# A change to a kernel

A Trainium2 kernel in raw Bass. Each change is traced through the code before it is run; then its result is given, and at the end why.

## The inputs

The reference program's inputs, by name, type and shape:

~~~text
x: float32 [16, 64, 128]
ctx_1024: float32 [16, 1601, 128]
mask_BxS2_bk0: bool [16, 1601]
L0_xattn_Wq: float32 [128, 1024]
L0_xattn_Wkv: float32 [128, 2048]
L0_xattn_Wo: float32 [1024, 128]
L0_xattn_ln1_w: float32 [128]
L0_xattn_ln1_b: float32 [128]
L0_xattn_ln2_w: float32 [128]
L0_xattn_ln2_b: float32 [128]
L0_attn_norm_w: float32 [128]
L0_attn_norm_b: float32 [128]
L0_attn_W_in: float32 [128, 256]
L0_attn_W_gate: float32 [128, 256]
L0_attn_W_dt: float32 [256, 256]
L0_attn_b_dt: float32 [256]
L0_attn_W_B: float32 [256, 16]
L0_attn_W_C: float32 [256, 16]
L0_attn_A_log: float32 [256, 16]
L0_attn_W_out: float32 [256, 128]
L0_ffn_g1: float32 [128]
L0_ffn_g2: float32 [128]
L0_ffn_Wq: float32 [128, 128]
L0_ffn_Wkc: float32 [32, 128]
L0_ffn_Wvc: float32 [32, 128]
L0_ffn_Wo: float32 [128, 128]
L0_ffn_Wr: float32 [8, 128]
L0_ffn_expert_bias: float32 [8]
L0_ffn_sW1: float32 [128, 128]
L0_ffn_sW2: float32 [128, 128]
L0_ffn_sW3: float32 [128, 128]
L0_ffn_eW1: float32 [8, 128, 128]
L0_ffn_eW2: float32 [8, 128, 128]
L0_ffn_eW3: float32 [8, 128, 128]
L1_xattn_g1: float32 [128]
L1_xattn_b1: float32 [128]
L1_xattn_g2: float32 [128]
L1_xattn_b2: float32 [128]
L1_xattn_Wq: float32 [128, 1024]
L1_xattn_Wkv: float32 [128, 2048]
L1_xattn_Wout: float32 [1024, 128]
L1_attn_in_proj_w: float32 [512, 128]
L1_attn_conv_w: float32 [256, 1, 4]
L1_attn_conv_b: float32 [256]
L1_attn_A_log: float32 [4]
L1_attn_dt_w: float32 [4, 256]
L1_attn_dt_b: float32 [4]
L1_attn_B_w: float32 [256, 256]
L1_attn_C_w: float32 [256, 256]
L1_attn_D: float32 [4]
L1_attn_ln_w: float32 [256]
L1_attn_ln_b: float32 [256]
L1_attn_out_proj_w: float32 [128, 256]
L1_ffn_w_gate: float32 [352, 128]
L1_ffn_w_up: float32 [352, 128]
L1_ffn_w_down: float32 [128, 352]
~~~

## The kernel

This version passes the check below. Parts that the changes do not touch are left out, as marked.

~~~python
from contextlib import ExitStack
import numpy as np
import concourse.bass as bass
from concourse import mybir
F32 = mybir.dt.float32
F16 = mybir.dt.float16
BF16 = mybir.dt.bfloat16
U8 = mybir.dt.uint8
U32 = mybir.dt.uint32
I32 = mybir.dt.int32
ALU = mybir.AluOpType
ACT = mybir.ActivationFunctionType
AX = mybir.AxisListType
P = 128
B, L, D = 16, 64, 128
# ... lines 16 to 18 left out
S = 1601
# ... lines 20 to 22 left out
H, DH = 16, 64
INNER = H * DH
# ... lines 25 to 37 left out
class Steps:
    def __init__(self, eng, sem, base=0):
        self.eng, self.sem, self.base, self.n = eng, sem, base, 0
    def mark(self, ins):
        self.n += 1
        return ins.then_inc(self.sem, 1)
    def wait(self):
        self.eng.wait_ge(self.sem, self.base + self.n)
    def link(self, ins):
        self.mark(ins)
        self.wait()
# ... lines 49 to 77 left out
def keep_clock(pe, bank, ident, n):
    for _ in range(n):
        pe.matmul(bank[:, 0:P], ident[:, :], ident[:, :], start=True, stop=True)
def constants(nc, glob, name):
    ident, fold = glob["ident"], glob["fold"]
    made = glob["sem"](f"{name}_made")
    with nc.Block() as block:
        @block.gpsimd
        def _(pool):
            pool.memset(ident[:, :], 0.0).then_inc(made, 1)
            pool.wait_ge(made, 1)
            pool.affine_select(out=ident[:, :], in_=ident[:, :], compare_op=ALU.not_equal, fill=1.0, base=0,
                               pattern=[[-1, P]], channel_multiplier=1).then_inc(made, 1)
            pool.wait_ge(made, 2)
            pool.affine_select(out=fold[:, :], in_=ident[:, :], compare_op=ALU.not_equal, fill=-1.0, base=-(P - 1),
# ... lines 93 to 98 stand in the diff
    with ExitStack() as st:
        def sb(n, shape, dt=F32):
            return st.enter_context(nc.sbuf_tensor(f"{name}_{n}", shape, dt))
        def sem(n):
            return glob["sem"](f"{name}_{n}")
        psum = st.enter_context(nc.psum_tensor(f"{name}_psum", [P, 8, 512], F32))
# ... lines 105 to 107 left out
        qk_hi, qk_lo = ([sb(f"qk_{part}{s}", [P, H, D], F16) for s in range(2)] for part in ("hi", "lo"))
        vo_both = sb("vo_both", [P, 2, H * (D + 1)])
        vo_c, vo_l = (vo_both[:, k, :].rearrange("p (h d) -> p h d", d=D + 1) for k in range(2))
        vec = loaded["vec"] if loaded else sb("vec", [P, 4])
        w1, b1, w2, b2 = (vec[:, k:k + 1] for k in range(4))
# ... lines 113 to 124 left out
        prep_ready, prep_act, front_normal = sem("prep_ready"), sem("prep_act"), sem("front_normal")
# ... lines 126 to 150 left out
        def kept(n):
            return kept_rows[bass.ds(n, 1), :, :, :, :].rearrange("o p s j d -> (o p) s j d")
        def load_x(sp, n, par):
            sp.dma_start(x_both[par][:, :, :, :], kept(n)).then_inc(x_kept[par], 16)
# ... lines 155 to 163 left out
        def store_x(sp, n):
            wait_alone(sp, x16_ready, n + 1)
            sp.dma_start(kept(n), x16[:, :, :, :]).then_inc(x_stored, 16)
            wait_alone(sp, x_stored, 16 * (n + 1))
        def store_high(sp):
            sp.wait_ge(x_hi_ready, 1)
            sp.dma_start(kept(0)[:, 0, :, :], x16[:, 0, :, :]).then_inc(high_stored, 16)
            sp.wait_ge(high_stored, 16)
        def store_low(sp):
            sp.wait_ge(x16_ready, 1)
            sp.dma_start(kept(0)[:, 1, :, :], x16[:, 1, :, :]).then_inc(x_stored, 16)
# ... lines 175 to 188 left out
        def context_stats(v, wait, n, par, i, part):
# ... lines 190 to 200 left out
            elif part == AGGR:
                if not (isinstance(n, int) and n == 0):
                    wait(v, xt_ready, n)
                wait(v, norm_steps, steps.base + steps.n)
# ... lines 205 to 207 left out
                steps.wait()
                steps.mark(v.scalar_tensor_tensor(xmean[:, :], xd[:, :], -0.5, even, ALU.mult, ALU.add))
                steps.mark(v.scalar_tensor_tensor(xd2[:, :], xd[:, :], 0.25, xd[:, :], ALU.mult, ALU.mult))
                steps.wait()
                steps.mark(v.scalar_tensor_tensor(xvar[:, :], xm2[:, :], 1.0 / D, xd2[:, :], ALU.mult, ALU.add))
            else:
                steps.wait()
# ... lines 215 to 234 left out
        def context_guess(v, wait, n):
            steps = Steps(v, norm_steps, n * NORM_STEPS)
            steps.n = NORM_STEPS - GUESS
            wait(v, norm_steps, steps.base + steps.n)
            for k in range(GUESS):
                if k:
                    steps.wait()
                steps.mark(rsqrt_step(v, k, xr[:, :], xrv[:, :], xrt[:, :]))
# ... lines 243 to 262 left out
        def context_normal(pool, wait, n, par):
            if not (isinstance(n, int) and n == 0):
                pool.wait_ge(x16_ready, n)
            wait(pool, norm_steps, (n + 1) * NORM_STEPS)
# ... lines 267 to 272 left out
        with ExitStack() as pre:
            def tmp(n, shape, dt=F32):
                return pre.enter_context(nc.sbuf_tensor(f"{name}_{n}", shape, dt))
            if loaded:
# ... lines 277 to 284 stand in the diff
            lat, latx = tmp("lat", [P, NT, D]), tmp("latx", [P, NT, D])
            lnT = tmp("lnT", [P, TOK])
            K_C, K_L, V_C, V_L, WQ_T, LAT, LATX, QK = range(8)
            VO = QK + 4
            N_PREP = VO + 4
# ... lines 290 to 298 stand in the diff
                    eng.wait_ge(lnT_ready, 1)
                elif n == LATX:
# ... lines 301 to 309 left out
            def copy_of(n, made):
                if isinstance(made, tuple):
                    return heads_of(*made), by_heads(n)
                return made[:, :, :].rearrange("p g d -> p (g d)"), slot_of(n)
            with nc.Block() as block:
                @block.sync
                def _(sp):
                    q, kv, o = w_dram["Wq"], w_dram["Wkv"], w_dram["Wo"]
                    if not loaded:
                        for k, n in enumerate(("w1", "b1", "w2", "b2")):
                            sp.dma_start(vec[:, k:k + 1], w_dram[n].rearrange("(d o) -> d o", o=1)).then_inc(vec_in, 16)
                        sp.dma_start(Wkv[:, 0:INNER], kv[:, 0:INNER]).then_inc(k_in, 16)
                        sp.dma_start(Wkv[:, INNER:2 * INNER], kv[:, INNER:2 * INNER]).then_inc(v_in, 16)
                    if not masked:
                        load_raw(sp, 0, 0, 0)
                    if not loaded:
                        sp.dma_start(Wq[:, :], q).then_inc(q_in, 16)
                        sp.dma_start(Wo[:, :, :], o.rearrange("(g p) d -> p g d", p=P)).then_inc(o_in, 16)
# ... lines 328 to 340 left out
                def _(pe):
                    def item(n, parts, by_pairs=False):
# ... lines 343 to 345 left out
                        for k, (fn, a, b) in enumerate(parts):
# ... lines 347 to 350 left out
                        ins.then_inc(prep_ready, 1)
                    def turned(n, src):
                        item(n, [(1, src[:, g * P:(g + 1) * P], ident[:, :]) for g in range(8)])
                    def heads(n, left, right, at):
                        parts = []
                        for h in range(at, at + 8):
                            r = slice(DH * (h % 2), DH * (h % 2) + DH)
                            parts.append((0, left[r, h // 2, :], right[r, h // 2, :]))
# ... lines 359 to 365 stand in the diff
                    if not loaded:
                        pe.wait_ge(q_in, 16)
                    turned(WQ_T, Wq)
                    pe.wait_ge(lat_ready, 1)
                    item(LAT, [(1, lat[:, t, :], ident[:, :]) for t in range(NT)])
                    pe.wait_ge(lat_ready, 2)
                    item(LATX, [(1, latx[:, t, :], ident[:, :]) for t in range(NT)])
                    for k, (m, right) in enumerate(((K_C, kT_c), (K_L, kT_l))):
                        read(pe, WQ_T)
                        read(pe, m)
                        for at in range(2):
                            heads(QK + 2 * k + at, WqT, right, 8 * at)
                    if not loaded:
                        pe.wait_ge(o_in, 16)
                    for k, (m, left) in enumerate(((V_C, vT_c), (V_L, vT_l))):
                        read(pe, m)
                        for at in range(2):
                            heads(VO + 2 * k + at, left, Wo, 8 * at)
                    read(pe, N_PREP - 4)
# ... lines 385 to 400 stand in the diff
                                act.wait_ge(lnT_ready, 1)
                                act.activation(lnT_hi[:, :], lnT[:, :], ACT.Copy).then_inc(lnT_hi_ready, 1)
# ... lines 403 to 418 left out
                        halves(pool, 0)
                @block.vector
# ... lines 421 to 430 stand in the diff
                        folds()
                    else:
                        v.wait_ge(glob["x_in"], 16)
                    for t in range(NT):
                        steps.mark(v.bn_stats(stats[:, t, :], xres[:, t, :]))
                    steps.wait()
                    for t in range(NT):
                        steps.mark(v.bn_aggr(mv[:, t, :], stats[:, t, :]))
                    if loaded:
                        steps.wait()
# ... lines 441 to 444 left out
                    for t in range(NT):
                        steps.mark(v.tensor_scalar(lat[:, t, :], xres[:, t, :], mv[:, t, 0:1], r2[:, t:t + 1], ALU.subtract, ALU.mult))
                    steps.wait()
                    v.tensor_copy(latx[:, :, 0:D - 1], lat[:, :, 0:D - 1]).then_inc(lat_ready, 1)
                    v.memset(latx[:, :, D - 1:D], 1.0).then_inc(lat_ready, 1)
                    if not masked:
# ... lines 451 to 455 left out
                        rsqrt_step(v, RSQRT_STEPS - 1, xr[:, :], xrv[:, :], xrt[:, :]).then_inc(root_steps, ROOT_STEPS)
                        v.wait_ge(root_steps, ROOT_STEPS)
# ... lines 458 to 464 stand in the diff
                    for n in halved:
                        k = halved[n] - 1
# ... lines 467 to 476 left out
def twice_normal(v, steps, mv, roots, rt, rv, eps2):
    var = mv[:, :, 1:2].rearrange("p t o -> p (t o)")
    steps.mark(v.tensor_scalar(rv[:, 1, :], var, 1.0 + eps2, LN_EPS * eps2, ALU.mult, ALU.add))
    steps.link(v.tensor_scalar(rv[:, 0, :], var, LN_EPS, None, ALU.add))
    rsqrt(v, steps, *(x[:, :, :].rearrange("p k t -> p (k t)") for x in (roots, rv, rt)))
def attention_loop(nc, glob, name, st, sb, sem, psum, held, mask_dram, context_stats, context_normal):
    ident, xres = glob["ident"], glob["xres"]
    lnT_hi, lnT_lo, latT_hi, latT_lo, lat_hi, lat_lo, qk_hi, qk_lo, vo_both, vo_c, vo_l = (
        held[k] for k in ("lnT_hi", "lnT_lo", "latT_hi", "latT_lo", "lat_hi", "lat_lo", "qk_hi", "qk_lo", "vo_both", "vo_c", "vo_l"))
    masked = mask_dram is not None
    KW = KT * P
    NC_ = HL // P
# ... lines 489 to 491 left out
    x_kept, xT_front, xT_back, xT_low = (held[k] for k in ("x_kept", "xT_front", "xT_back", "xT_low"))
    load_x, load_xT_front, load_xT_rest, xt_ready = (held[k] for k in ("load_x", "load_xT_front", "load_xT_rest", "xt_ready"))
    if not masked:
        load_raw, store_x, store_low, halves = held["load_raw"], held["store_x"], held["store_low"], held["halves"]
        context_mean, context_guess = held["context_mean"], held["context_guess"]
    x_hi, x_lo = ([held["x_both"][k][:, s, :, :] for k in range(2)] for s in range(2))
    xT_hi, xT_lo = ([held["xT_both"][k][:, s, :] for k in range(2)] for s in range(2))
# ... lines 499 to 505 left out
    sum_c, sum_l = sb("sum_c", [P, H, 2, L]), sb("sum_l", [P, H, 2, L])
    halved_sums = vo_both[:, :, :].rearrange("p k d -> p (k d)").bitcast(F16)
    sum16 = {k: [halved_sums[:, (2 * n + part) * 2 * HL:(2 * n + part + 1) * 2 * HL].rearrange("p (h a l) -> p h a l", a=2, l=L)
                 for part in range(2)] for n, k in enumerate("cl")}
# ... lines 510 to 515 left out
    shift, shift_rows = sb("shift", [NC_, 2, P]), sb("shift_rows", [NC_, 2, 2, P], F16)
# ... lines 517 to 556 left out
    def items(par, first, last, pre=False):
        todo = []
        if pre or (par == 1 and not last):
            todo += [("q", k) for k in range(Q_ITEMS)]
        if pre or not (last and par == 1):
            todo += [("max", k) for k in MAX_ORDER] + [("turn", 0)]
        double = max(0, len(todo) + LEAD[par] + sum(PAUSE[par]) - TURN_BY)
        paused = ("q", Q_ITEMS - 1)
        if not pre and par == 0 and not first:
            todo += [("out", k) for k in range(OUT_ITEMS)]
        out, u = {}, 1 + LEAD[par]
        for item in todo:
            out.setdefault(u, []).append(item)
            if item[0] == "max" and double and len(out[u]) == 1 and item[1] % 4 == 0:
                double -= 1
            else:
                u += 1 + {paused: PAUSE[par][0], ("max", 2 * NC_ - 1): PAUSE[par][1], ("out", 0): 1, ("out", 1): 1}.get(item, 0)
        if not pre:
            out[LAST] = [("lat", 0)]
        return out
# ... lines 577 to 602 left out
        def ready(self, item, bank=1):
            return 2 * (base_items(self.i, self.par, self.first, 0) + self.index[item]) + 1 + bank
        def free(self, item, bank=1):
# ... lines 606 to 611 left out
        def ready(self, item, bank=1):
# ... lines 613 to 630 left out
    def wait_alone(eng, sem, value):
        if not isinstance(value, int):
            value = eng.to_reg(value)
        eng.wait_ge(held["prep_done"], 1)
# ... lines 635 to 659 left out
    with nc.Block() as block:
        @block.sync
        def _(sp):
# ... lines 663 to 673 left out
            def before(at):
# ... lines 675 to 679 left out
                for x in (held["lat_hi"], held["lat_lo"]):
                    for k in range(2):
                        here, there = (slice(L * q, L * q + L) for q in (k, 1 - k))
                        sp.dma_start(x[there, 1, :, :], x[here, 0, :, :]).then_inc(held["lat_crossed"], 16)
# ... lines 684 to 863 left out
        def _(act):
            def parts(at, item):
# ... lines 866 to 870 left out
                for bank in range(2):
# ... lines 872 to 875 left out
                    act.activation(high, src, ACT.Copy, scale=Q_UNIT).then_inc(hi_ready, 1)
# ... lines 877 to 887 left out
            def latents_sums(done, par):
                act.wait_ge(pv_done, done)
                for k in range(2):
                    act.activation(sum_l[:, 8 * k:8 * k + 8, par, :], aux[:, k * HALF:(k + 1) * HALF].rearrange("p (h l) -> p h l", l=L),
                                   ACT.Copy).then_inc(aux_free, 1)
# ... lines 893 to 896 left out
            def body(at):
# ... lines 898 to 908 left out
                act.activation(sum_c[:, 0:8, at.par, :], acc[0].rearrange("p (h l) -> p h l", l=L), ACT.Copy).then_inc(sum_out, 1)
            every(act, before, body)
            for k, (part, src, hs) in enumerate(LAST_SUMS):
                act.wait_ge(pv_done, B * STEPS - (2, 1, 0, 0)[k])
                act.activation(sum16[part][0][:, hs, 1, :], src, ACT.Copy).then_inc(last_high, 1)
        @block.gpsimd
        def _(pool):
# ... lines 916 to 941 left out
            def mask_col(n, par, i, exps=None):
# ... lines 943 to 945 left out
                pool.wait_ge(held["prep_done"], 1)
                pool.tensor_scalar(bcol[par][:, 0:CT], mcol[par][:, 0:CT], **add_mask)
                pool.tensor_scalar(bcol[par][0:TAIL, CT:KT], mcol[par][0:TAIL, CT:KT], **add_mask).then_inc(bcol_ready, 1)
            def pair(i):
                pool.wait_ge(held["lat_crossed"], 4 * 16)
# ... lines 951 to 1014 left out
        def _(v):
# ... lines 1016 to 1024 left out
            def consume(at, item):
# ... lines 1026 to 1056 left out
                elif kind == "turn":
# ... lines 1058 to 1063 left out
                    v.tensor_tensor(shift[:, :, :], shift[:, :, :], turned, ALU.subtract).then_inc(aux_free, 2)
                    v.wait_ge(aux_free, at.free(item))
                    v.tensor_tensor(shift_rows[:, :, 1, :], shift[:, :, :], shift_rows[:, :, 0, :], ALU.subtract).then_inc(shift_ready, 1)
# ... lines 1067 to 1069 left out
            def project(a, at, ready, pair):
# ... lines 1071 to 1079 left out
                steps.wait()
# ... lines 1081 to 1121 left out
            for k, (part, src, hs) in enumerate(LAST_SUMS):
# ... lines 1123 to 1140 left out
            steps.mark(v.tensor_tensor(tile, tile, prod[:, 0:1, :], ALU.add))
def normal_stats(v, steps, src, stats, mv):
    for t in range(src.shape[1]):
        steps.mark(v.bn_stats(stats[:, t, :], src[:, t, :]))
    steps.wait()
# ... lines 1146 to 1152 stand in the diff
    WIDE = DI + 2 * N
    HALVES = 2
    CW = TOK // HALVES
    with ExitStack() as st:
        def sb(n, shape, dt=F32):
            return st.enter_context(nc.sbuf_tensor(f"{name}_{n}", shape, dt))
        def sem(n):
            return glob["sem"](f"{name}_{n}")
        psum = st.enter_context(nc.psum_tensor(f"{name}_psum", [P, 8, 512], F32))
        slot = [psum[:, 2 * k:2 * k + 2, :].rearrange("p a b -> p (a b)") for k in range(4)]
        vec, b_dt = sb("vec", [P, 2]), sb("b_dt", [P, KH])
        W_in, W_gate, W_out = sb("W_in", [P, DI]), sb("W_gate", [P, DI]), sb("W_out", [P, KH, D])
        W_rest, W_inT, W_fold = sb("W_rest", [P, KH, WIDE]), sb("W_inT", [P, DI]), sb("W_fold", [P, WIDE])
        A = sb("A", [P, KH, N])
# ... lines 1167 to 1172 left out
        pick, bc = sb("pick", [2 * N, N, P]), sb("bc", [2 * N, TOK])
        bc_dram = glob["bc_dram"]
        c_row = [sb(f"c_row{q}", [P, TOK]) for q in range(2)]
        state = [[sb(f"state{q}{k}", [P, TOK]) for k in range(KH)] for q in range(2)]
        read = [[sb(f"read{q}{k}", [P, TOK]) for k in range(KH)] for q in range(2)]
# ... lines 1178 to 1183 stand in the diff
        z_made, dtz_ready, gate_made, gate_copied, gate_ready = (sem(n) for n in ("z_made", "dtz_ready", "gate_made", "gate_copied", "gate_ready"))
        pick_ready, A_ready, c_out = sem("pick_ready"), sem("A_ready"), sem("c_out")
        c_in = [sem(f"c_in{q}") for q in range(2)]
# ... lines 1187 to 1205 left out
        def states(body):
            for s in range(N):
                body(Of(s))
        with nc.Block() as block:
            @block.sync
            def _(sp):
# ... lines 1212 to 1214 left out
                sp.dma_start(W_rest[:, :, DI:DI + N], w["W_B"].rearrange("(k p) m -> p k m", p=P)).then_inc(rest_in, 16)
                sp.dma_start(W_rest[:, :, DI + N:WIDE], w["W_C"].rearrange("(k p) m -> p k m", p=P)).then_inc(rest_in, 16)
                for k, n in enumerate(("norm_w", "norm_b")):
                    sp.dma_start(vec[:, k:k + 1], w[n].rearrange("(d o) -> d o", o=1)).then_inc(vec_in, 16)
                sp.dma_start(b_dt[:, :], w["b_dt"].rearrange("(k p) -> p k", p=P), allow_slow_non_contiguous=True).then_inc(vec_in, 16)
                sp.dma_start(W_gate[:, :], w["W_gate"]).then_inc(late_in, 16)
                sp.dma_start(W_out[:, :, :], w["W_out"].rearrange("(k p) m -> p k m", p=P)).then_inc(late_in, 16)
                sp.wait_ge(bc_ready, 1)
# ... lines 1223 to 1228 stand in the diff
                        if s:
# ... lines 1230 to 1235 stand in the diff
                for t in range(NT):
                    ins = pool.tensor_scalar(u[:, t, :], xres[:, t, :], mv[:, t, 0:1], r1[:, t:t + 1], ALU.subtract, ALU.mult)
                ins.then_inc(norm_ready, 1)
                pool.wait_ge(norm_ready, NT + 1)
                pool.tensor_tensor(xres[:, :, :], xres[:, :, :], u[:, :, :], ALU.add).then_inc(res_ready, 1)
                def body(o):
                    if o.q == 1 and o.s + 1 < N:
# ... lines 1243 to 1254 left out
            def _(pe):
                def product(dst, parts, made):
                    for c in range(HALVES):
                        for n, (a, b) in enumerate(parts):
                            ins = pe.matmul(dst[:, half(c)], a, b[:, half(c)], start=n == 0, stop=n == len(parts) - 1)
                    ins.then_inc(made, 1)
                keep_clock(pe, slot[1], ident, 8)
# ... lines 1262 to 1274 left out
                keep_clock(pe, slot[1], ident, 5)
# ... lines 1276 to 1319 left out
            def _(act):
                act.activation(pick[:, :, :], ident[0:2 * N, 0:N].unsqueeze(2).to_broadcast([2 * N, N, P]), ACT.Copy).then_inc(pick_ready, 1)
                act.wait_ge(in_turned, 1)
                act.activation(W_inT[:, :], slot[2][:, 0:DI], ACT.Copy).then_inc(inT_ready, 1)
# ... lines 1324 to 1326 left out
                act.activation(W_fold[:, :], slot[3][:, 0:WIDE], ACT.Copy).then_inc(fold_ready, 1)
                act.wait_ge(vec_in, 48)
                act.wait_ge(turned, 1)
                act.activation(xnT[:, :], slot[0], ACT.Identity, scale=vec[:, 0:1], bias=vec[:, 1:2]).then_inc(xnT_ready, 1)
# ... lines 1331 to 1334 left out
                act.activation(bc[:, :], slot[3][0:2 * N, :], ACT.Copy).then_inc(bc_ready, 1)
# ... lines 1336 to 1340 left out
                def body(o):
# ... lines 1342 to 1348 left out
                    if o.first:
                        for k in range(KH):
                            act.wait_ge(gate_made, k + 1)
                            act.activation(gate[k][:, :], slot[k], ACT.Copy).then_inc(gate_copied, 1)
# ... lines 1353 to 1357 left out
            def _(v):
# ... lines 1359 to 1393 left out
                v.wait_ge(state_ready, N * KH * HALVES)
                v.wait_ge(gate_ready, KH)
                for c in range(HALVES):
                    for k in range(KH):
                        v.wait_ge(summed, (N - 1) * KH + k + 1)
                        v.tensor_tensor(drive[k][:, half(c)], y[k][:, half(c)], gate[k][:, half(c)], ALU.mult).then_inc(gated, 1)
                v.wait_ge(res_ready, 1)
                res = xres[:, :, :].rearrange("p t d -> p (t d)")
                for c in range(HALVES):
# ... lines 1403 to 1409 stand in the diff
    NW = 4 + 3 * (1 + NE)
    GT = 4
    GROUPS = NT // GT
    WR = DK + NE
    WT_ITEMS = [range(0, UP)] + [range(k, min(k + 8, NW)) for k in range(UP, NW, 8)]
    with ExitStack() as st:
        def sb(n, shape, dt=F32):
            return st.enter_context(nc.sbuf_tensor(f"{name}_{n}", shape, dt))
        def sem(n):
            return glob["sem"](f"{name}_{n}")
        psum = st.enter_context(nc.psum_tensor(f"{name}_psum", [P, 8, 512], F32))
        slot = [psum[:, 2 * k:2 * k + 2, :].rearrange("p a b -> p (a b)") for k in range(4)]
        W, WT = sb("W", [P, NW, D]), sb("WT", [P, NW, D])
        W_hi, W_lo = (sb(n, [P, NW - UP, D], F16) for n in ("W_hi", "W_lo"))
        vec, bias_r = sb("vec", [P, 2]), sb("bias_r", [P, NE])
# ... lines 1425 to 1451 left out
        pT_ready_v = sem("pT_ready_v")
        (xf_ready, xf_turned, lg_made, lg_read, rw_less, rw_exp, top_less, top_exp, comb_ready) = (
# ... lines 1454 to 1460 stand in the diff
        W_hi_ready, W_lo_ready, xf_hi_ready, xf_lo_ready, hid_hi_ready, hid_lo_ready = (
            sem(n) for n in ("W_hi_ready", "W_lo_ready", "xf_hi_ready", "xf_lo_ready", "hid_hi_ready", "hid_lo_ready"))
        def scores(g):
            return psum[:, 0:NH, g * GT * L:(g + 1) * GT * L].rearrange("p h (t c) -> p t h c", c=L)
        with nc.Block() as block:
            @block.sync
            def _(sp):
                for k, n in enumerate(("g1", "g2")):
                    sp.dma_start(vec[:, k:k + 1], w[n].rearrange("(d o) -> d o", o=1)).then_inc(gains_in, 16)
                sp.dma_start(W[:, Q, :], w["Wq"]).then_inc(heads_in, 16)
# ... lines 1471 to 1474 left out
                sp.dma_start(W[:, O, :], w["Wo"]).then_inc(heads_in, 16)
                for at, s, e, loaded in ((UP, "sW1", "eW1", up_in), (GATED, "sW3", "eW3", gated_in), (DOWN, "sW2", "eW2", down_in)):
# ... lines 1477 to 1491 stand in the diff
                    ins = pool.tensor_scalar(u[:, t, :], xres[:, t, :], mv[:, t, 0:1], r1[:, t:t + 1], ALU.subtract, ALU.mult)
                ins.then_inc(u_ready, 1)
# ... lines 1494 to 1509 left out
            def _(pe):
                def product(dst, lhs, rhs, made):
# ... lines 1512 to 1514 left out
                    ins.then_inc(made, 1)
                def weights(n, dst):
                    for k, j in enumerate(WT_ITEMS[n]):
# ... lines 1518 to 1530 stand in the diff
                product(slot[2], WT[:, Q, :], nxT, q_made)
                product(slot[3], WT[:, K4, :], nxT, k_made)
                keep_clock(pe, slot[0], ident, 5)
                pe.wait_ge(q_ready, 1)
                pe.wait_ge(k_ready, 1)
# ... lines 1536 to 1548 left out
                for n in range(1, len(WT_ITEMS)):
# ... lines 1550 to 1554 left out
                    weights(n, slot[2 + n % 2])
# ... lines 1556 to 1601 left out
                def expert(dst, at, made):
# ... lines 1603 to 1612 left out
                    ins.then_inc(made, 1)
# ... lines 1614 to 1639 left out
            def _(act):
                def weights(n, src):
                    items = WT_ITEMS[n]
                    act.wait_ge(wt_made, n + 1)
                    if n == 0:
                        act.activation(WT[:, 0:VR, :].rearrange("p j d -> p (j d)"), src[:, 0:VR * P], ACT.Copy)
                        act.activation(WT[:, VR, 0:WR], src[:, VR * P:VR * P + WR], ACT.Copy)
                        act.activation(WT[:, O, :], src[:, O * P:(O + 1) * P], ACT.Copy).then_inc(wt_ready, 1)
                    else:
                        act.activation(WT[:, items[0]:items[-1] + 1, :].rearrange("p j d -> p (j d)"), src[:, 0:len(items) * P], ACT.Copy).then_inc(wt_ready, 1)
# ... lines 1650 to 1655 stand in the diff
                weights(0, slot[0])
                act.wait_ge(q_made, 1)
                act.activation(qT[:, :], slot[2], ACT.Copy).then_inc(q_ready, 1)
                act.wait_ge(v_made, 1)
                act.activation(vals[:, :, :, :].rearrange("p t b d -> p (t b d)"), slot[2][:, 0:2 * NT * DK], ACT.Copy).then_inc(v_ready, 1)
                exps(0)
                weights(1, slot[3])
                exps(1)
                for n in range(2, len(WT_ITEMS)):
                    weights(n, slot[2 + n % 2])
                act.wait_ge(pT_made, 1)
                act.activation(probsT[0][:, :, :, :].rearrange("p t k c -> p (t k c)"), slot[0], ACT.Copy).then_inc(pT_ready, 1)
                for g in range(GROUPS):
                    act.wait_ge(ho_made, g + 1)
                    act.activation(heads_outT[g][:, :], psum[:, 4 + g, :], ACT.Copy).then_inc(ho_ready, 1)
                for g in range(GROUPS):
                    act.wait_ge(u_turned, g + 1)
                    act.activation(xfT[:, g * GT * P:(g + 1) * GT * P], slot[0][:, g * GT * P:(g + 1) * GT * P], ACT.Copy, scale=vec[:, 1:2]).then_inc(uT_ready, 1)
# ... lines 1674 to 1676 left out
                for c in range(2):
                    act.activation(xf_hi[:, 512 * c:512 * c + 512], psum[:, 6 + c, :], ACT.Copy, scale=vec[:, 1:2]).then_inc(xf_hi_ready, 1)
# ... lines 1679 to 1681 left out
                def high(e):
# ... lines 1683 to 1685 left out
                    act.activation(hid_hi[e % HIDDEN][:, :], hid[e % HIDDEN][:, :], ACT.Copy).then_inc(hid_hi_ready, 1)
# ... lines 1687 to 1698 left out
            def _(v):
# ... lines 1700 to 1768 left out
                steps.wait()
# ... lines 1770 to 1778 left out
                steps.wait()
# ... lines 1780 to 1789 left out
                steps.wait()
# ... lines 1791 to 1800 left out
def three_parts(v, steps, src, parts, rest, high, ready):
# ... lines 1802 to 1805 left out
    steps.wait()
    for g in (1, 2):
        r = slice(32 * g, 32 * g + 32)
        ins = steps.mark(v.tensor_copy(parts[r, :], rest[r, :]))
    steps.wait()
# ... lines 1811 to 1813 left out
def state_space_block(nc, glob, w, w_next):
    name, ident, xres = "ssd", glob["ident"], glob["xres"]
# ... lines 1816 to 1821 left out
    with ExitStack() as st:
        def sb(n, shape, dt=F32):
            return st.enter_context(nc.sbuf_tensor(f"{name}_{n}", shape, dt))
        def sem(n):
            return glob["sem"](f"{name}_{n}")
        psum = st.enter_context(nc.psum_tensor(f"{name}_psum", [P, 8, 512], F32))
        slot = [psum[:, 2 * k:2 * k + 2, :].rearrange("p a b -> p (a b)") for k in range(4)]
# ... lines 1829 to 1832 left out
        until, after, unseen = sb("until", [P, P]), sb("after", [P, P]), sb("unseen", [P, P])
# ... lines 1834 to 1851 left out
        next_in, zeroed, wq_ready, wq_turned = (sem(n) for n in ("next_in", "zeroed", "wq_ready", "wq_turned"))
# ... lines 1853 to 1867 left out
        with nc.Block() as block:
            @block.sync
            def _(sp):
# ... lines 1871 to 1882 left out
                for k, n in enumerate(("w_gate", "w_up")):
                    at = k * FT * D
                    sp.dma_start(Wall[:, at:at + (FT - 1) * D].rearrange("p (t d) -> p t d", d=D),
                                 w_next[n][0:(FT - 1) * P, :].rearrange("(t p) d -> p t d", p=P)).then_inc(next_in, 16)
                    sp.dma_start(Wall[0:FREST, at + (FT - 1) * D:at + FT * D], w_next[n][(FT - 1) * P:FI, :]).then_inc(next_in, 16)
                sp.dma_start(Wall[:, DOWN:DOWN + FI], w_next["w_down"]).then_inc(next_in, 16)
# ... lines 1889 to 1908 left out
            def _(pe):
# ... lines 1910 to 1923 left out
                def product(dst, parts, made):
# ... lines 1925 to 1928 left out
                    ins.then_inc(made, 1)
# ... lines 1930 to 2019 left out
            def _(act):
# ... lines 2021 to 2023 left out
                act.activation(WT[:, 0:6, :].rearrange("p j d -> p (j d)"), slot[0][:, 0:6 * P], ACT.Copy).then_inc(wt_ready, 1)
                act.activation(dtwT[:, :, :].rearrange("p k h -> p (k h)"), slot[0][:, 6 * P:6 * P + KH * NH], ACT.Copy).then_inc(wt_ready, 1)
                act.wait_ge(turned, 1)
                act.activation(uT[:, :], slot[2], ACT.Copy).then_inc(uT_ready, 1)
# ... lines 2028 to 2034 left out
                act.activation(bT[0][:, :], slot[3], ACT.Copy).then_inc(bc_ready_a, 1)
                act.wait_ge(c_made, 1)
                act.activation(cT[0][:, :], slot[1], ACT.Copy).then_inc(bc_ready_a, 1)
# ... lines 2038 to 2041 left out
                for g in range(2):
                    act.wait_ge(xtok_made, g + 1)
                    act.activation(xtok[:, 4 * g:4 * g + 4, :, :].rearrange("p t h c -> p (t h c)"), slot[g], ACT.Copy).then_inc(xtok_ready, 1)
# ... lines 2045 to 2059 left out
            def _(v):
# ... lines 2061 to 2080 left out
                v.wait_ge(next_in, 16 * 5)
# ... lines 2082 to 2142 left out
def quantize_front(v, steps, x, big, xn, scale, rinv):
    shape = list(x.shape)
    steps.link(v.tensor_reduce(scale, x, AX.X, ALU.max, apply_absolute_value=True))
# ... lines 2146 to 2158 left out
def fp4_block(nc, glob, out):
    name, ident, xres = "fp4", glob["ident"], glob["xres"]
# ... lines 2161 to 2166 left out
    with ExitStack() as st:
        def sb(n, shape, dt=F32):
            return st.enter_context(nc.sbuf_tensor(f"{name}_{n}", shape, dt))
        def sem(n):
            return glob["sem"](f"{name}_{n}")
        psum = st.enter_context(nc.psum_tensor(f"{name}_psum", [P, 8, 512], F32))
        slot = [psum[:, 2 * k:2 * k + 2, :].rearrange("p a b -> p (a b)") for k in range(4)]
# ... lines 2174 to 2190 left out
        with nc.Block() as block:
# ... lines 2192 to 2256 left out
            def _(act):
                def turned(g):
                    act.wait_ge(u_turned, g + 1)
                    act.activation(uT[g][:, :], psum[:, 4 + g, :], ACT.Copy).then_inc(uT_ready, 1)
# ... lines 2261 to 2268 left out
                for t in range(NT):
# ... lines 2270 to 2273 left out
                    act.activation(hT[t % 2][0:FREST, FT - 1, :], psum[0:FREST, 4 + t % 2, (FT - 1) * P:FT * P], ACT.Copy).then_inc(hT_ready, 1)
            @block.vector
            def _(v):
# ... lines 2277 to 2286 left out
                for g in range(UG):
                    for t in range(g * UT, (g + 1) * UT):
                        steps.mark(v.tensor_scalar(u[:, t, :], xres[:, t, :], mv[:, t, 0:1], r1[:, t:t + 1], ALU.subtract, ALU.mult))
                    steps.wait()
# ... lines 2291 to 2314 left out
def perceiver(nc, ins, out):
    with ExitStack() as ctx:
        taken = []
        glob = {"sem": lambda n: taken.append(nc.alloc_semaphore(n)) or taken[-1]}
        for n, shape in (("ident", [P, P]), ("fold", [P, P]), ("xres", [P, NT, D])):
            glob[n] = ctx.enter_context(nc.sbuf_tensor(n, shape, F32))
        xres = glob["xres"]
        glob["bc_dram"] = nc.dram_tensor("ssm_bc_rows", (32, TOK), F32, kind="Internal").ap()
        glob["kept_rows"] = nc.dram_tensor("context_rows", (B, P, 2, KT, D), F16, kind="Internal").ap()
        x_in = glob["sem"]("x_in")
        def weights(prefix):
            return {n[len(prefix):]: a for n, a in ins.items() if n.startswith(prefix)}
        def end_stage():
            nc.clear_and_free_semaphores(taken)
            nc.all_engine_barrier()
            taken.clear()
# ... lines 2331 to 2335 left out
        constants(nc, glob, "const")
        w = weights("L0_xattn_")
# ... lines 2338 to 2350 stand in the diff
        for n, shape in (("gateT", [P, FI]), ("upT", [P, FI]), ("downT", [P, FT, D])):
            glob[n] = ctx.enter_context(nc.sbuf_tensor(f"fp_{n}", shape, F32))
        state_space_block(nc, glob, weights("L1_attn_"), weights("L1_ffn_"))
        end_stage()
        fp4_block(nc, glob, out)
        end_stage()
def kernel(**inputs):
# ... lines 2358 to 2360 left out
    arrays, ins = {}, {}
    for name, a in inputs.items():
        a = np.ascontiguousarray(a)
        arrays[f"in_{name}"] = a
        ins[name] = nc.dram_tensor(f"in_{name}", a.shape, mybir.dt.from_np(a.dtype), kind="ExternalInput").ap()
# ... lines 2366 to 2369 left out
~~~

## The check

Each version is built for the chip and then run in the instruction-level simulator with its race detector on. The run must end, and the outputs must be finite and agree with the reference within bounds. A version can fail by a data race, a semaphore race, a deadlock, NaN or inf, wrong values, a read of memory that it has not written, or a refusal by the build. The simulator fills memory that was never written with NaN and refuses most reads of bytes that still belong to an earlier tile. The race detector takes semaphore waits and drains, with what follows from them, as order. Queue order serves between TensorE's matmuls and transposes, except in the row-tile case below; on another engine it does not order a compute instruction's write after an earlier compute instruction's read, whatever the distance. It also counts as data races, when nothing orders them, two engines on one PSUM bank and 32-partition quadrant, reads included; two matmuls from different row tiles of one tiling mode into one bank and quadrant; and two Pool instructions in which different Q7 cores both read or both write the same 16 partitions, the cores being counted from each operand's start partition. A wait on an engine's compute instruction covers its earlier compute instructions. Most reads of SBUF or PSUM bytes last written under another tensor's name are refused, padding included.

## Change 1, to the kernel above

~~~diff
--- before.py
+++ after.py
@@ -93,6 +93,7 @@
                                pattern=[[0, P]], channel_multiplier=1).then_inc(made, 1)
             pool.wait_ge(made, 3)
 ATTENTION_WEIGHTS = {"vec": [P, 4], "Wq": [P, INNER], "Wkv": [P, 2 * INNER], "Wo": [P, H // 2, D]}
+FOLDED_KEYS = {"F1": [P, D], "F2": [P, D], "kT_c": [P, H // 2, D], "kT_l": [P, H // 2, D]}
 def cross_attention(nc, glob, name, ctx_dram, mask_dram, w_dram, loaded=None):
     masked = mask_dram is not None
     ident, fold, xres = glob["ident"], glob["fold"], glob["xres"]
@@ -277,8 +278,8 @@
                 Wq, Wkv, Wo = (loaded[n] for n in ("Wq", "Wkv", "Wo"))
             else:
                 Wq, Wkv, Wo = (tmp(n, shape) for n, shape in ATTENTION_WEIGHTS.items() if n != "vec")
-            F1, F2 = tmp("F1", [P, D]), tmp("F2", [P, D])
-            WqT, kT_c, kT_l, vT_c, vT_l = (tmp(n, [P, H // 2, D]) for n in ("WqT", "kT_c", "kT_l", "vT_c", "vT_l"))
+            F1, F2, kT_c, kT_l = (loaded[n] if loaded else tmp(n, shape) for n, shape in FOLDED_KEYS.items())
+            WqT, vT_c, vT_l = (tmp(n, [P, H // 2, D]) for n in ("WqT", "vT_c", "vT_l"))
             stats, mv = tmp("stats", [P, NT, 6]), tmp("mv", [P, NT, 2])
             roots, rt, rv = (tmp(n, [P, 2, NT]) for n in ("roots", "rt", "rv"))
             r2 = roots[:, 1, :]
@@ -290,9 +291,14 @@
             by_act = {K_C: kT_c, K_L: kT_l, V_C: vT_c, V_L: vT_l, WQ_T: WqT,
                       VO: (vo_c, 0), VO + 1: (vo_c, 8), VO + 2: (vo_l, 0), VO + 3: (vo_l, 8)}
             halved = {QK + k: k + 1 for k in range(4)}
+            folded = (K_C, K_L) if loaded else ()
             def act_count(n):
-                return sum(k <= n for k in by_act)
+                return sum(k <= n and k not in folded for k in by_act)
+            def made(n):
+                return n + 1 - len(folded)
             def read(eng, n):
+                if n in folded:
+                    return
                 if n in by_act:
                     eng.wait_ge(prep_act, act_count(n))
                 elif n == LAT:
@@ -359,7 +365,7 @@
                         item(n, parts, True)
                     keep_clock(pe, slot_psum[3], ident, 4 if loaded else 10)
                     pe.wait_ge(fold_ready, 1)
-                    for n, f, o in ((K_C, F1, 0), (K_L, F2, 0), (V_C, F1, INNER), (V_L, F2, INNER)):
+                    for n, f, o in ((K_C, F1, 0), (K_L, F2, 0), (V_C, F1, INNER), (V_L, F2, INNER))[len(folded):]:
                         if not loaded:
                             pe.wait_ge(v_in if o else k_in, 16)
                         item(n, [(0, Wkv[:, o + g * P:o + (g + 1) * P], f[:, :]) for g in range(8)])
@@ -385,16 +391,16 @@
                     keep_clock(pe, slot_of(N_PREP), ident, 4)
                 @block.scalar
                 def _(act):
-                    for n in range(N_PREP):
+                    for n in range(len(folded), N_PREP):
                         if n in by_act:
-                            act.wait_ge(prep_ready, n + 1)
+                            act.wait_ge(prep_ready, made(n))
                             out, src = copy_of(n, by_act[n])
                             act.activation(out, src, ACT.Copy).then_inc(prep_act, 1)
                         elif n == LATX:
-                            act.wait_ge(prep_ready, n + 1)
+                            act.wait_ge(prep_ready, made(n))
                             act.activation(latT_hi[:, :], slot_of(n), ACT.Copy).then_inc(latT_hi_ready, 1)
                         elif n in halved:
-                            act.wait_ge(prep_ready, n + 1)
+                            act.wait_ge(prep_ready, made(n))
                             k = halved[n] - 1
                             act.activation(heads_of(qk_hi[k // 2], 8 * (k % 2)), by_heads(n), ACT.Copy).then_inc(qk_hi_ready, 1)
                             if k == 1:
@@ -421,10 +427,11 @@
                 def _(v):
                     steps = Steps(v, dve_steps)
                     def folds():
-                        for f, w, b in ((F1, w1, b1), (F2, w2, b2)):
+                        for f, w, b in () if loaded else ((F1, w1, b1), (F2, w2, b2)):
                             steps.link(v.tensor_scalar(f[:, :], fold[:, :], w, None, ALU.mult))
-                            ins = steps.mark(v.tensor_copy(f[:, D - 1:D], b))
-                        steps.wait()
+                            steps.mark(v.tensor_copy(f[:, D - 1:D], b))
+                        if not loaded:
+                            steps.wait()
                         v.tensor_copy(vo_c[:, :, D:D + 1], ident[:, D - 1:D].unsqueeze(1).to_broadcast([P, H, 1]))
                         v.tensor_copy(vo_l[:, :, D:D + 1], ident[:, D - 1:D].unsqueeze(1).to_broadcast([P, H, 1])).then_inc(fold_ready, 1)
                     if loaded:
@@ -458,7 +465,7 @@
                         for j in range(FRONT):
                             ins = normal_tile(v, j, 0)
                         ins.then_inc(front_normal, 1)
-                    v.wait_ge(prep_ready, LAT + 1)
+                    v.wait_ge(prep_ready, made(LAT))
                     v.tensor_scalar(lnT[:, :], slot_of(LAT), w2, b2, ALU.mult, ALU.add).then_inc(lnT_ready, 1)
                     v.wait_ge(latT_hi_ready, 1)
                     v.tensor_tensor(latT_lo[:, :], slot_of(LATX), latT_hi[:, :], ALU.subtract).then_inc(latT_lo_ready, 1)
@@ -1146,7 +1153,7 @@
     for t in range(src.shape[1]):
         steps.mark(v.bn_aggr(mv[:, t, :], stats[:, t, :]))
     steps.wait()
-def selective_scan(nc, glob, w):
+def selective_scan(nc, glob, w, w_next, ahead):
     name, ident, xres = "ssm", glob["ident"], glob["xres"]
     DI, N = 256, 16
     KH = DI // P
@@ -1178,6 +1185,7 @@
         drive = [sb(f"drive{k}", [P, TOK]) for k in range(KH)]
         b_wide, drive_p = sb("b_wide", [P, TOK]), sb("drive_p", [P, TOK])
         in_in, A_in, rest_in, vec_in, late_in = (sem(n) for n in ("in_in", "A_in", "rest_in", "vec_in", "late_in"))
+        next_in = sem("next_in")
         steps_v, norm_ready, turned, xnT_ready = (sem(n) for n in ("steps_v", "norm_ready", "turned", "xnT_ready"))
         in_turned, inT_ready, fold_made, fold_ready = (sem(n) for n in ("in_turned", "inT_ready", "fold_made", "fold_ready"))
         dt_made, dt_exp, dt_ln, dt_ready, bc_made, bc_ready = (sem(n) for n in ("dt_made", "dt_exp", "dt_ln", "dt_ready", "bc_made", "bc_ready"))
@@ -1223,6 +1231,12 @@
                 sp.dma_start(bc_dram, bc[:, :]).then_inc(c_out, 16)
                 sp.wait_ge(c_out, 16)
                 for s in range(N):
+                    if s == N // 2:
+                        for k, n in enumerate(("w1", "b1", "w2", "b2")):
+                            sp.dma_start(ahead["vec"][:, k:k + 1], w_next[n].rearrange("(d o) -> d o", o=1)).then_inc(next_in, 16)
+                        sp.dma_start(ahead["Wkv"][:, :], w_next["Wkv"]).then_inc(next_in, 16)
+                        sp.dma_start(ahead["Wq"][:, :], w_next["Wq"]).then_inc(next_in, 16)
+                        sp.dma_start(ahead["Wo"][:, :, :], w_next["Wo"].rearrange("(g p) d -> p g d", p=P)).then_inc(next_in, 16)
                     if s > 1:
                         sp.wait_ge(read_ready, (s - 1) * KH)
                     if s % 2 == 0 and s + 2 < N:
@@ -1230,6 +1244,7 @@
                             sp.wait_ge(drive_p_ready, s // 2)
                         sp.dma_start(b_wide[:, :], bc_dram[s + 2:s + 3, :].to_broadcast([P, TOK])).then_inc(b_in, 16)
                     sp.dma_start(c_row[s % 2][:, :], bc_dram[N + s:N + s + 1, :].to_broadcast([P, TOK])).then_inc(c_in[s % 2], 16)
+                sp.wait_ge(next_in, 16 * 7)
             @block.gpsimd
             def _(pool):
                 pool.wait_ge(norm_ready, NT)
@@ -1403,7 +1418,7 @@
                     v.wait_ge(out_made, c + 1)
                     steps.mark(v.tensor_tensor(res[:, half(c)], res[:, half(c)], slot[2][:, half(c)], ALU.add))
                 steps.wait()
-def expert_block(nc, glob, w, w_next, ahead):
+def expert_block(nc, glob, w, ahead):
     name, ident, xres = "moe", glob["ident"], glob["xres"]
     NE, TOP, NH, DK = 8, 2, 4, 32
     Q, K4, VR, O, UP, GATED, DOWN = 0, 1, 2, 3, 4, 4 + 1 + NE, 4 + 2 * (1 + NE)
@@ -1454,7 +1469,7 @@
             sem(n) for n in ("xf_ready", "xf_turned", "lg_made", "lg_read", "rw_less", "rw_exp", "top_less", "top_exp", "comb_ready"))
         (up_made, gated_made, silu_ready, hid_ready, down_made, added, res_ready) = (
             sem(n) for n in ("up_made", "gated_made", "silu_ready", "hid_ready", "down_made", "added", "res_ready"))
-        next_in = sem("next_in")
+        folds_made, keys_made, keys_kept = sem("folds_made"), sem("keys_made"), sem("keys_kept")
         u_ready = sem("u_ready")
         gains_in = sem("gains_in")
         u_turned, uT_ready = sem("u_turned"), sem("uT_ready")
@@ -1477,15 +1492,14 @@
                     sp.dma_start(W[:, at, :], w[s]).then_inc(loaded, 16)
                     sp.dma_start(W[:, at + 1:at + 1 + NE, :], w[e].rearrange("e f d -> f e d")).then_inc(loaded, 16)
                 sp.dma_start(bias_r[:, :], w["expert_bias"].rearrange("(o e) -> o e", o=1).to_broadcast([P, NE])).then_inc(bias_in, 16)
-                for k, n in enumerate(("w1", "b1", "w2", "b2")):
-                    sp.dma_start(ahead["vec"][:, k:k + 1], w_next[n].rearrange("(d o) -> d o", o=1)).then_inc(next_in, 16)
-                sp.dma_start(ahead["Wkv"][:, :], w_next["Wkv"]).then_inc(next_in, 16)
-                sp.dma_start(ahead["Wq"][:, :], w_next["Wq"]).then_inc(next_in, 16)
-                sp.dma_start(ahead["Wo"][:, :, :], w_next["Wo"].rearrange("(g p) d -> p g d", p=P)).then_inc(next_in, 16)
-                sp.wait_ge(next_in, 16 * 7)
             HEADS_IN = 16 * (1 + NH + 3)
             @block.gpsimd
             def _(pool):
+                for n, f in enumerate((ahead["F1"], ahead["F2"])):
+                    gain, shift = (ahead["vec"][:, 2 * n + k:2 * n + k + 1] for k in range(2))
+                    pool.tensor_scalar(f[:, :], glob["fold"][:, :], gain, 1.0, ALU.mult, ALU.mult).then_inc(folds_made, 1)
+                    pool.wait_ge(folds_made, 2 * n + 1)
+                    pool.tensor_copy(f[:, D - 1:D], shift).then_inc(folds_made, 1)
                 pool.iota(number[:, :], pattern=[[1, NE]], base=0, channel_multiplier=0).then_inc(counted, 1)
                 pool.wait_ge(norm_ready, NT)
                 for t in range(NT):
@@ -1518,13 +1532,20 @@
                         rows = WR if j == VR else P
                         ins = pe.transpose(dst[:, k * P:k * P + rows], W[0:rows, j, :], ident[0:rows, 0:rows])
                     ins.then_inc(wt_made, 1)
-                keep_clock(pe, slot[3], ident, 15)
+                keep_clock(pe, slot[1], ident, 4)
+                for n, f in enumerate((ahead["F1"], ahead["F2"])):
+                    pe.wait_ge(folds_made, 2 * n + 2)
+                    for g in range(H // 2):
+                        ins = pe.matmul(slot[2 + n][:, g * P:(g + 1) * P], ahead["Wkv"][:, g * P:(g + 1) * P], f[:, :], start=True, stop=True)
+                    ins.then_inc(keys_made, 1)
+                keep_clock(pe, slot[1], ident, 3)
                 for t in range(NT):
                     pe.wait_ge(norm_ready, t + 1)
                     ins = pe.transpose(slot[1][:, t * P:(t + 1) * P], nx[:, t, :], ident[:, :])
                 ins.then_inc(turned, 1)
                 pe.wait_ge(heads_in, HEADS_IN)
                 weights(0, slot[0])
+                pe.wait_ge(keys_kept, 2)
                 keep_clock(pe, slot[3], ident, 3)
                 pe.wait_ge(wt_ready, 1)
                 pe.wait_ge(nxT_ready, 1)
@@ -1650,6 +1671,9 @@
                 def exps(g):
                     act.wait_ge(less_ready, g + 1)
                     act.activation(less[g][:, :, :, :], less[g][:, :, :, :], ACT.Exp, scale=float(1.0 / np.sqrt(np.float32(DK)))).then_inc(exp_ready, 1)
+                for n, kept in enumerate((ahead["kT_c"], ahead["kT_l"])):
+                    act.wait_ge(keys_made, n + 1)
+                    act.activation(kept[:, :, :].rearrange("p g d -> p (g d)"), slot[2 + n], ACT.Copy).then_inc(keys_kept, 1)
                 act.wait_ge(gains_in, 32)
                 act.wait_ge(turned, 1)
                 act.activation(nxT[:, :], slot[1], ACT.Copy, scale=vec[:, 0:1]).then_inc(nxT_ready, 1)
@@ -2338,13 +2362,14 @@
         cross_attention(nc, glob, "x0", ins["ctx_1024"], None,
                         {"Wq": w["Wq"], "Wkv": w["Wkv"], "Wo": w["Wo"], "w1": w["ln1_w"], "b1": w["ln1_b"], "w2": w["ln2_w"], "b2": w["ln2_b"]})
         end_stage()
-        selective_scan(nc, glob, weights("L0_attn_"))
-        end_stage()
         w = weights("L1_xattn_")
         w = {"Wq": w["Wq"], "Wkv": w["Wkv"], "Wo": w["Wout"], "w1": w["g1"], "b1": w["b1"], "w2": w["g2"], "b2": w["b2"]}
         with ExitStack() as held:
-            loaded = {n: held.enter_context(nc.sbuf_tensor(f"next_{n}", shape, F32)) for n, shape in ATTENTION_WEIGHTS.items()}
-            expert_block(nc, glob, weights("L0_ffn_"), w, loaded)
+            loaded = {n: held.enter_context(nc.sbuf_tensor(f"next_{n}", shape, F32))
+                      for n, shape in (ATTENTION_WEIGHTS | FOLDED_KEYS).items()}
+            selective_scan(nc, glob, weights("L0_attn_"), w, loaded)
+            end_stage()
+            expert_block(nc, glob, weights("L0_ffn_"), loaded)
             end_stage()
             cross_attention(nc, glob, "x1", ins["ctx_1024"], ins["mask_BxS2_bk0"], w, loaded)
             end_stage()
~~~

### Trace

1. Hunks, in order.
 - New dict `FOLDED_KEYS`: F1, F2 `[P, D]`, kT_c, kT_l `[P, 8, D]`.
 - `cross_attention` takes those four from `loaded` when it is given.
 - New `folded` and `made(n)`; `act_count` and `read` skip K_C and K_L.
 - The PE fold list is sliced by `[len(folded):]`.
 - ACT prep loop starts at `len(folded)`; its three `prep_ready` values become `made(n)`.
 - DVE `folds()` skips F1/F2 when loaded; the LAT wait becomes `made(LAT)`.
 - `selective_scan` gains `w_next, ahead`, semaphore `next_in`, seven DMAs at `s == N // 2`, and a final SP wait.
 - `expert_block` loses those DMAs. It gains `folds_made`, `keys_made`, `keys_kept`, Pool code for F1/F2, 16 PE matmuls into slot[2]/slot[3], and two ACT copies.
 - `perceiver` allocates `loaded` before the scan.

2. The dict unpacking. The order F1, F2, kT_c, kT_l matches the targets. `for f, w, b in () if loaded else (...)` parses as one conditional expression. `copy_of(n, made)` shadows the new function `made` only through its own parameter, and it uses that parameter as the tuple or tensor, as before. In x0 `loaded` is None, so `folded = ()`, `made(n) = n + 1`, and everything keeps its old value.

3. Does the `prep_ready` arithmetic hold in x1? K_C=0, K_L=1 are folded. PE items in order are V_C=2, V_L=3, WQ_T=4, LAT=5, LATX=6, QK=7..10, VO=11..14. Their increments give 1, 2, 3, 4, 5, 6..9, 10..13. `made(2)=1`, `made(4)=3`, `made(LAT)=4`, `made(6)=5`, `made(14)=13`. Each equals its item's own position, so no waiter asks for a count that never comes.

4. Does `prep_act` agree? ACT increments it for 2, 3, 4, 11, 12, 13, 14. `act_count(2)=1`, `act_count(4)=3`, `act_count(11)=4`, `act_count(14)=7`. The sums match. The tail `read(pe, N_PREP - 4)` is `read(VO)`, which waits for 4; VO is the fourth copy.

5. PSUM slot reuse in x1 prep. The body of `item` (343 to 350) is left out. A reuse wait of the `read(pe, N_PREP - 4)` kind, applied to item 4, would name item 0 and return at once. Slot 0 has then had no writer in this stage, so returning is sound. Item 5 meets the same with item 1. Item 3 lands in the bank pair that `keep_clock(pe, slot_psum[3], ...)` wrote, both on PE.

6. Operands in x1. `heads(QK + 2 * k + at, WqT, right, ...)` reads kT_c/kT_l with no local wait, since `read(pe, m)` returns. Their writer is ACT in the previous stage. PE there waits `keys_kept, 2`, and `nc.all_engine_barrier()` follows in `end_stage()`. F1/F2 for V_C/V_L were written by Pool under the same names, before the same barrier. The handles are the `next_...` tensors throughout, so no bytes are read under a foreign name.

7. `folds()` when loaded. The two vo copies run with no step wait before them. They read `ident` and write column D of `vo_c`/`vo_l`, neither of which depends on F1. `fold_ready` is still incremented by the second copy, so PE's `wait_ge(fold_ready, 1)` is met. `Steps` counts its own marks, so dropping four shifts both marks and waits. The bn_aggr results in x1 still get `if loaded: steps.wait()`.

8. Scan DMAs. Four `vec` columns plus Wkv, Wq, Wo make seven, 112 on `next_in`, and `sp.wait_ge(next_in, 16 * 7)` asks for 112. The Trainium skill warns that an intermediate count on a semaphore shared by DMAs says nothing about which landed; here only the full total is waited on. In the loop, s=0 and s=7 issue nothing new, s=8 issues seven without waiting, s=15 is unchanged. No engine in the scan touches `ahead`. The final wait orders the increments before the clear in `end_stage`.

9. Could the DMAs hit bytes a late x0 access uses? x0 ends with its own `end_stage()` barrier before `loaded` is allocated, and the old scan tensors relied on that barrier too.

10. Pool folds. n=0: tensor_scalar makes 1, wait 1, tensor_copy makes 2. n=1: tensor_scalar makes 3, `wait_ge(folds_made, 3)`, tensor_copy makes 4. PE waits for 2, then 4. Could ts0 and ts1 make 2 with tc0 missing? GpSimd's queue is strict FIFO by the Trainium skill's engine description, and a wait on a later compute instruction covers the earlier compute instructions, so no. The write over column D-1 has its semaphore wait after the full write. All operands are SBUF fp32 starting at partition 0, so each Q7 core keeps its own partitions. `gain` is `vec[2n]`, `shift` is `vec[2n+1]`, matching (w1, b1), (w2, b2). Multiplying by 1.0 changes nothing. The next Pool instruction, `iota`, writes `number`, an unrelated tensor.

11. PE keys. `slot[2 + n][:, g*P:(g+1)*P]`, g=0,3,7, covers columns 0..127, 384..511, 896..1023: four matmuls per bank, none crossing one. Each has `start=True` on disjoint columns and no accumulation, so clearing the bank's bits harms nothing. Operands equal the old `item(K_C, [(0, Wkv[:, g*P...], f)])`, and the ACT copy of 1024 columns reads only written words.

12. Bank conflicts in moe. While ACT reads banks 4..7, PE may write slot[1] (`keep_clock`, transposes: banks 2, 3) and slot[0] (`weights(0, slot[0])`: bank 0). For n=0, ACT reads slot[2] while PE writes slot[3]; those are different banks. The first return to slot[3] is `keep_clock(pe, slot[3], ident, 3)`, and `pe.wait_ge(keys_kept, 2)` stands just before it. `product(slot[2], ...)` comes later still.

13. Is there a cycle? Pool folds wait for nothing outside Pool. PE keys need Pool. ACT copies need PE, then ACT waits `gains_in` and `turned`. PE reaches `turned` without `keys_kept`, then waits `keys_kept`, which ACT issues before waiting for `turned`. The chain is acyclic.

14. Removed SP wait in moe: `next_in` went with its DMAs, and the other loads keep their consumers' waits.

15. Space. Held is 16 + 4096 + 8192 + 4096 + 512 + 512 + 4096 + 4096 = 25616 bytes per partition in the scan. The moe gains 9216. The x1 loop also gains 9216, because the four no longer leave with `pre`. The scan's and loop's full tensor lists are left out, so totals cannot be formed. The printed scan tensors come to roughly 80 KB, which shows no overflow.

16. Weighing. Counts, bank order and cross-stage ownership all close. The riskiest new access is ACT's read of banks 4 to 7, closed by `keys_made` before it and `pe.wait_ge(keys_kept, 2)` after it. What remains is space that the printed lines cannot total. The forecast is a pass.

Verdict before the run: it passes the check (chance of passing: 85 in 100).

### Result

The version passed the check.

## Why change 1 passed

A near version failed with a data race:

~~~text
PsumBankConflict: PSUM bank conflict (core 0): PE WRITE(moe_psum) and the earlier Activation READ(moe_psum) both use PSUM bank 6, partitions 0-31, and nothing orders them: the earlier instruction is Activation instruction #1123 and engine PE is only synchronized with Activation instructions through #1121.
Prior Instruction I-15175 : ACT Activation wait:S[moe_keys_made]>=2 out=[dt.float32@next_kT_l_set:[[1024, 128], [1, 1024]]] in=[dt.float32@moe_psum_set+3072:[[4096, 128], [1, 1024]], 0, 1, 0] func=ActivationFunctionType.Copy  update:S[moe_keys_kept]++1
[cut]
~~~

From that version to this one:

~~~diff
--- before.py
+++ after.py
@@ -1546,8 +1546,8 @@
                 pe.wait_ge(heads_in, HEADS_IN)
                 weights(0, slot[0])
+                pe.wait_ge(keys_kept, 2)
                 keep_clock(pe, slot[3], ident, 3)
                 pe.wait_ge(wt_ready, 1)
                 pe.wait_ge(nxT_ready, 1)
-                pe.wait_ge(keys_kept, 2)
                 product(slot[2], WT[:, Q, :], nxT, q_made)
                 product(slot[3], WT[:, K4, :], nxT, k_made)
~~~

Slot[3] (banks 6 and 7) is where this could most easily have broken. PE puts the second key product there, ACT copies it to `kT_l`, and PE then returns with `keep_clock(pe, slot[3], ident, 3)`, which writes columns 0 to 127 of bank 6.

`pe.wait_ge(keys_kept, 2)` stands before that call, and both ACT copies increment `keys_kept`, so PE cannot touch bank 6 until ACT has finished.

In the near version the same wait stood after `keep_clock` and after the `wt_ready` and `nxT_ready` waits, just before `product(slot[2], ...)`. The message shows the gap: the ACT copy I-15175 reads `moe_psum_set+3072`, the start of bank 6, waits for `moe_keys_made` of 2, and increments `moe_keys_kept`. A PE write to that bank and partitions 0-31 is unordered with it, since PE was synchronised with ACT only through #1121 and the read is #1123. The part of the message shown does not print the PE instruction; it must be a `keep_clock` matmul, since that call is the only PE write between the old and new place of the wait.

The deciding rule, that only one engine may use a bank and quadrant at a time, is in the check and in the Trainium skill's PSUM page, which calls a collision a hardware error.

The trace in hindsight. The forecast was right. Step 12 decided it: it names `keep_clock(pe, slot[3], ident, 3)` as the first return to slot[3] and `keys_kept` as the guard before it. Recounted: 25616 and 9216 bytes, 112 on `next_in`, `prep_ready` up to 13 and `prep_act` up to 7 all stand.

Step 5 rested on the left-out body of `item`. Steps 8 and 13 leaned on engine code that is only partly printed. Step 15 could not total space. Step 10 closed the `folds_made` question with strict FIFO and with the check's rule that a wait on an engine's compute instruction covers its earlier compute instructions; that rule is enough for this run. The pass settles these for the checker and the build, while chip behaviour is not run.

To carry over. When new work borrows a PSUM slot for another engine to copy out, find the first later TensorE write to those banks, clock-keeping matmuls included, and check that the wait on the copy stands before it.
